# A change to a kernel

A Trainium2 kernel in Tile for eight cores. Each change is traced through the code before it is run; then its result is given, and at the end why.

## The inputs

From the reference program:

~~~python
kernel_name = 'mk_conv_preact_d2_conv_nchw384_a4d7be'
~~~

The reference program's inputs, by name, type and shape, before any split over the cores:

~~~text
x: bfloat16 [2, 384, 256, 256]
L0_conv_fft_filter: bfloat16 [384, 8, 5]
L0_conv_w_in: bfloat16 [384, 384]
L0_conv_w_dw: bfloat16 [384, 1, 3, 3]
L0_conv_w_out: bfloat16 [384, 192]
L1_conv_alpha_detail: bfloat16 [1, 384, 1, 1]
~~~

## The kernel

This version passes the check below. Parts that the changes do not touch are left out, as marked.

~~~python
from collections import deque
import numpy as np
import ml_dtypes
from concourse import mybir
import concourse.bass as bass
from concourse.libnrt import fabric_of, logical_to_physical_core_id, PhysicalAddress
from concourse.kernels.custom_comms.mesh import tile_mesh_alltoall_device, tile_mesh_allgather_device
BF = mybir.dt.bfloat16
FP = mybir.dt.float32
ACT = mybir.ActivationFunctionType
ALU = mybir.AluOpType
AX = mybir.AxisListType
GR = [list(range(8))]
CH = 578
GD = 36
NCH = 4 * CH
# ... lines 17 to 39 left out
def _tables():
# ... lines 41 to 49 left out
    selc = np.zeros((64, 64, 128), np.float32)
# ... lines 51 to 55 left out
    pm = np.zeros((128, 2), np.float32)
# ... lines 57 to 59 left out
    seld = np.zeros((9, 128, 128), np.float32)
    selh = np.zeros((18, 128, 128), np.float32)
    for ro in range(8):
        for co in range(16):
            o = _px(ro, co)
            for dy in (-1, 0, 1):
                for dx in (-1, 0, 1):
# ... lines 67 to 71 left out
                    if r == -1 and 0 <= c < 16:
                        h, st = c, 16
                    elif r == 8 and 0 <= c < 16:
                        h, st = 32 + c, 16
                    elif c == -1 and 0 <= r < 8:
                        h, st = 64 + r, 8
                    elif c == 16 and 0 <= r < 8:
                        h, st = 80 + r, 8
                    else:
                        h, st = {(-1, -1): 96, (-1, 16): 98, (8, -1): 100, (8, 16): 102}[(r, c)], 1
                    selh[tap, o, h] = 1
                    selh[9 + tap, o, h + st] = 1
    t["seld"] = seld
    t["selh"] = selh
# ... lines 86 to 115 left out
    for i, (n, m) in enumerate(cfg):
# ... lines 117 to 121 left out
    gm = np.zeros((128, 3, 32), np.float32)
    gmt = np.zeros((32, 3, 128), np.float32)
    for b in range(3):
        for p in range(128):
            gm[p, b, (b * 128 + p) // 12] = 1.0 / 96
            gmt[(b * 128 + p) // 12, b, p] = 1
    t["gm"], t["gmt"] = gm, gmt
    return t
def kernel(tc, ins, outs):
    nc = tc.nc
    x, out = ins["x"], outs[0]
    filt, w_in = ins["L0_conv_fft_filter"], ins["L0_conv_w_in"]
    w_dw, w_out = ins["L0_conv_w_dw"], ins["L0_conv_w_out"]
    alpha = ins["L1_conv_alpha_detail"]
    pid = nc.partition_id()
# ... lines 137 to 139 left out
    d_pm = nc.inline_tensor(tb["pm"], "t_pm")
    d_b64 = nc.inline_tensor(tb["b64"], "t_b64")
    d_selc = nc.inline_tensor(bf(tb["selc"]), "t_selc")
    d_seld = nc.inline_tensor(bf(tb["seld"]), "t_seld")
    d_selh = nc.inline_tensor(bf(tb["selh"]), "t_selh")
    d_am = nc.inline_tensor(tb["amain"], "t_am")
    d_ah = nc.inline_tensor(tb["ahalo"], "t_ah")
    d_kcs = nc.inline_tensor(bf(tb["kcs"]), "t_kcs")
    d_khs = nc.inline_tensor(bf(tb["khs"]), "t_khs")
    d_eps = nc.inline_tensor(np.broadcast_to(tb["eps"][:, None, :], (8, 128, 1)).astype(np.float32), "t_eps")
    d_gm = nc.inline_tensor(tb["gm"], "t_gm")
    d_gmt = nc.inline_tensor(tb["gmt"], "t_gmt")
# ... lines 152 to 158 left out
    G_d = [[nc.dram_tensor(f"G_d{b}{h}", [128, 8, 768], BF) for h in range(2)] for b in range(2)]
    X_d = [[nc.dram_tensor(f"X_d{b}{h}", [128, 8, 1536], BF) for h in range(2)] for b in range(2)]
    dma = nc.sync.dma_start
    evn = [0]
    def evict(o, i, w=None):
        evn[0] += 1
        if (evn[0] & 1 if w is None else w):
# ... lines 166 to 172 stand in the diff
            return pp.tile([128, 2, 1024], BF, name="psb", tag="ps")
        ident = cst.tile([128, 128], BF, name="ident")
        ones = cst.tile([128, 128], FP, name="ones")
        epst = cst.tile([128, 1], FP, name="epst")
        sc1 = [cst.tile([128, 3, 2], FP, name=f"sc1_{b}") for b in range(2)]
        Xn = [cst.tile([128, 2 * GX + G4], BF, name=f"Xn{i}") for i in range(2)]
        H2 = [cst.tile([115, G4], BF, name=f"H2{i}") for i in range(2)]
        KM = [cst.tile([128, 384], BF, name=f"KM{i}") for i in range(2)]
        KH = [cst.tile([115, 384], BF, name=f"KH{i}") for i in range(2)]
        am = cst.tile([128, 128], FP, name="am")
        ah = cst.tile([115, 128], FP, name="ah")
        hot = cst.tile([115, 128], FP, name="hot")
        idf = cst.tile([128, 128], FP, name="idf")
        epsd = cst.tile([128, 1], FP, name="epsd")
        alb = cst.tile([4, 12], BF, name="alb")
# ... lines 188 to 203 stand in the diff
                    for j in range(self.nj):
                        nc.vector.bn_stats(out=self.st[:, k, q * self.nj + j, :], in_=t[:, k, j * 512:(j + 1) * 512])
            def gather(self):
                pool, st = self.pool, self.st
                mv = pool.tile([128, 3, 2], FP, name="mv", tag="mv", bufs=1)
                for k in range(3):
                    nc.vector.bn_aggr(out=mv[:, k, :], in_=st[:, k])
                sq = pool.tile([128, 3, 1], FP, name="sq", tag="sq", bufs=1)
                nc.vector.tensor_tensor(sq[:], mv[:, :, 0:1], mv[:, :, 0:1], ALU.mult)
                nc.vector.tensor_tensor(mv[:, :, 1:2], mv[:, :, 1:2], sq[:], ALU.add)
                self.every = pool.tile([128, 8, 6], FP, name="every", tag="every", bufs=1)
                tile_mesh_allgather_device(tc, self.every[:], mv[:].rearrange("p a b -> p (a b)"), "R p f -> S p R f", replica_groups=GR, stream="a")
            def finish(self):
                pool = self.pool
                tot = pool.tile([128, 6], FP, name="tot", tag="tot", bufs=1)
                nc.vector.tensor_reduce(tot[:], self.every[:].rearrange("p r f -> p f r"), AX.X, ALU.add)
                pt = ps()
                for k in range(3):
                    nc.tensor.matmul(pt[0:32, 0, 0:2], lhsT=gm[:, k, :], rhs=tot[:, 2 * k:2 * k + 2], start=(k == 0), stop=(k == 2))
                gs_ = pool.tile([32, 2], FP, name="gs_", tag="gs_", bufs=1)
                nc.vector.tensor_copy(gs_[:], pt[0:32, 0, 0:2])
                g2 = pool.tile([32, 2], FP, name="g2", tag="g2", bufs=1)
                nc.vector.tensor_tensor(g2[:, 0:1], gs_[:, 0:1], gs_[:, 0:1], ALU.mult)
                nc.vector.tensor_tensor(g2[:, 0:1], gs_[:, 1:2], g2[:, 0:1], ALU.subtract)
                nc.scalar.activation(g2[:, 1:2], g2[:, 0:1], ACT.Sqrt, bias=epst[0:32, :])
                nc.vector.reciprocal(gs_[:, 1:2], g2[:, 1:2])
                pt = ps()
                for k in range(3):
                    nc.tensor.matmul(pt[:, 0, 2 * k:2 * k + 2], lhsT=gmt[:, k, :], rhs=gs_[:], start=True, stop=True)
                nc.vector.tensor_copy(sc1[self.b][:].rearrange("p a b -> p (a b)"), pt[:, 0, 0:6])
        class L1:
            def __init__(self, lp, kp, nland):
                self.lp = lp
                self.xb = deque((Xn[i], H2[i]) for i in range(2))
                self.xi = {}
                self.look = 1
                self.done = 0
                self.land = [kp.tile([128, 7, 1024], BF, name=f"land{i}") for i in range(nland)]
                self.nl = 0
# ... lines 243 to 260 stand in the diff
                nc.vector.tensor_tensor(sq[:, 0:1], mv[:, 0:1], mv[:, 0:1], ALU.mult)
                nc.vector.tensor_tensor(mv[:, 1:2], mv[:, 1:2], sq[:, 0:1], ALU.add)
                pt = ps()
                nc.tensor.matmul(pt[:, 0, 0:2], lhsT=ones[:], rhs=mv[:], start=True, stop=True)
                nc.vector.tensor_copy(mv[:], pt[:, 0, 0:2])
                nc.vector.tensor_tensor(sq[:, 0:1], mv[:, 0:1], mv[:, 0:1], ALU.mult)
                nc.vector.tensor_tensor(sq[:, 0:1], mv[:, 1:2], sq[:, 0:1], ALU.subtract)
                nc.scalar.activation(sq[:, 1:2], sq[:, 0:1], ACT.Sqrt, bias=epst[:])
                nc.vector.reciprocal(sq[:, 2:3], sq[:, 1:2])
                nc.vector.tensor_scalar(sq[:, 3:4], sq[:, 1:2], -1.0, None, ALU.add)
                nc.vector.scalar_tensor_tensor(KM[n][:, 0:128], idf[:], sq[:, 3:4], am[:], ALU.mult, ALU.add)
                nc.vector.scalar_tensor_tensor(KH[n][:, 0:128], hot[:], mv[0:115, 0:1], ah[:], ALU.mult, ALU.add)
                self.grp[g] += [mv, sq]
            def norm(self, i):
                g, e = divmod(i, 3)
                Xc, mv, sq = self.grp[g]
                X, H = self.xi[i] = self.xb.popleft()
                xv = X[:, GX:GX + G4].rearrange("p (r c f) -> p r c f", c=4, f=32)
                for hf in range(2):
                    nc.vector.tensor_scalar(xv[:, 0:16, :, hf * 16:hf * 16 + 16], Xc[:, hf, :, e].rearrange("p r (c f) -> p r c f", c=4),
                                            mv[:, 0:1], sq[:, 2:3], ALU.subtract, ALU.mult)
                for h0, h1, src, sh in ((0, 32, X[96:128], -1), (32, 33, X[127:128], -129), (33, 34, X[112:113], 127),
                                        (64, 96, X[0:32], 1), (96, 97, X[15:16], -127), (97, 98, X[0:1], 129),
# ... lines 284 to 289 stand in the diff
            def outs(self):
# ... lines 291 to 297 stand in the diff
                bufs = self.xi.pop(i)
                self.xb.append(bufs)
# ... lines 300 to 306 stand in the diff
                        nc.tensor.matmul(pt[:, u, 0:384], lhsT=Hh[:, pc + u, :], rhs=KH[n][:], start=False, stop=True)
                    sq = lp.tile([128, 2, 256], BF, name="sqr", tag="sqr")
# ... lines 309 to 324 stand in the diff
                            rank = arm.logical % 8
                            if rank == 0:
                                cc.wait_entry_barrier(synchronizes=[ld[:]])
                                cc.wait_inc(cc.sems[0], INC_TOTAL, acquire=[ld[:]])
                                continue
                            l0 = arm.logical - rank
                            dphys = logical_to_physical_core_id(l0, arm.node_id_4)
                            pa0 = PhysicalAddress.from_phys(dphys, node_id=arm.node_id_4) if isinstance(dphys, int) else dphys
                            mask = fab.reachable_engines(arm.pa.rid, arm.pa.pnc // 2, pa0.rid, pa0.pnc // 2)
# ... lines 334 to 340 stand in the diff
                nc.gpsimd.memset(X[:], 0.0)
                nc.gpsimd.memset(H[:], 1.0)
# ... lines 343 to 367 stand in the diff
            Wm = wp.tile([128, 48, 128], BF, name="Wm")
            WH = wp.tile([128, 48, 128], BF, name="WH")
            WE = wp.tile([128, 48, 96], BF, name="WE")
            gm = wp.tile([128, 3, 32], FP, name="gm")
            gmt = wp.tile([32, 3, 128], FP, name="gmt")
# ... lines 373 to 383 stand in the diff
                dma2(out=ident[:], in_=d_id[:])
                for h in range(2):
                    sl = slice(24 * h, 24 * h + 24)
                    ch = bass.ds(pid * 24 + 192 * h, 24)
                    dma2(out=nat[sl, 0:40], in_=filt[ch, :, :].rearrange("a k l -> a (k l)"))
                    dma2(out=nat[sl, 96:105], in_=w_dw[ch, :, :, :].rearrange("a o k l -> a (o k l)"))
                    dma2(out=nat[sl, 64 + 9 * h:73 + 9 * h], in_=w_dw[ch, :, :, :].rearrange("a o k l -> a (o k l)"))
                b64 = pr.tile([40, 64], FP, name="b64")
                dma2(out=b64[:], in_=d_b64[:])
                selt = pr.tile([128, 128, 128], BF, name="selt")
                selc, selh, seld = selt[0:64, 0:64], selt[64:82], selt[96:105]
# ... lines 395 to 408 stand in the diff
                wtap = pr.tile([128, 48], BF, name="wtap")
                w18, w9 = wtap[64:82], wtap[96:105]
                nc.scalar.copy(FT[:], pb[0:40, 0, 0:48])
                nc.scalar.copy(w18, pb[64:82, 0, 0:48])
                nc.scalar.copy(w9, pb[96:105, 0, 0:48])
                pt = ps()
                nc.tensor.matmul(pt[0:64, 0, 0:48], lhsT=b64[:], rhs=FT[:], start=True, stop=True)
                hh = pr.tile([64, 48], BF, name="hh")
                nc.scalar.copy(hh[:], pt[0:64, 0, 0:48])
                wo2 = pr.tile([128, 3, 2, 96], BF, name="wo2")
                for k in range(3):
                    nc.scalar.copy(wo2[:, k].rearrange("p c (r i) -> p c r i", i=12), wo[:, k, :].rearrange("p (r c i) -> p c r i", c=2, i=12))
                for k in range(3):
                    pb = ps(BF)
                    for j in range(3):
                        nc.tensor.transpose(pb[:, 0, j * 128:(j + 1) * 128], wn[:, j, k * 128:(k + 1) * 128], ident[:])
                    wv = winT[:, k, :].rearrange("p (s a i) -> p s a i", a=2, i=4)
                    for a in range(2):
                        nc.scalar.copy(wv[:, :, a, :], pb[:, 0, a * 192:(a + 1) * 192].rearrange("p (s i) -> p s i", i=4))
                for k in range(3):
                    pb = ps(BF)
                    for cc in range(2):
                        nc.tensor.transpose(pb[0:96, 0, cc * 128:(cc + 1) * 128], wo2[:, k, cc, :], ident[:])
# ... lines 432 to 444 stand in the diff
                        nc.tensor.matmul(pt[:, q // 8, (q % 8) * 48:(q % 8) * 48 + 48], lhsT=selc[:, g * 16 + q, :], rhs=hh[:], start=True, stop=True)
                    for k in range(2):
                        for r2 in range(2):
# ... lines 448 to 457 stand in the diff
                    nc.gpsimd.tensor_copy(WE[:, cs, 16 * h:16 * h + 16], Csb[:, cs, 112:128])
                    nc.gpsimd.tensor_copy(WE[:, cs, 32 + 16 * h:48 + 16 * h], Csb[:, cs, 0:16])
                    nc.gpsimd.tensor_copy(WE[:, cs, 64 + 8 * h:72 + 8 * h], Csb[:, cs, 15:128:16])
                    nc.gpsimd.tensor_copy(WE[:, cs, 80 + 8 * h:88 + 8 * h], Csb[:, cs, 0:128:16])
                for g in range(6):
                    pt = ps()
                    for q in range(8):
                        j = g * 8 + q
                        nc.tensor.matmul(pt[:, q // 4, (q % 4) * 128:(q % 4) * 128 + 128], lhsT=Csb[:, j, :], rhs=Dsb[:, j, :], start=True, stop=True)
                    nc.scalar.copy(Wm[:, g * 8:(g + 1) * 8, :].rearrange("p (a c) o -> p a (c o)", a=2), pt[:])
                for q in range(8):
# ... lines 469 to 522 stand in the diff
                        dma(out=T[:, hf].rearrange("p r a f -> p r (a f)"), in_=T_d[self.b][hf][:, :, s * 256:(s + 1) * 256])
                    return T
# ... lines 525 to 530 stand in the diff
                        ov = Eb[0:96, GD + i * CH:GD + (i + 1) * CH].rearrange("p (c f) -> p c f", f=34)[:, 0:16, 0:32].rearrange("p c (h f) -> p h c f", h=2)
                        iv = pt[0:96, 0, :].rearrange("p (h c f) -> p h c f", h=2, c=16)
                        if i % 2:
                            nc.vector.tensor_copy(ov, iv)
                        else:
                            nc.scalar.copy(ov, iv)
# ... lines 537 to 543 stand in the diff
                    for i in range(4):
                        pt = ps()
                        hv = Hv[:, i, 0:16, 0:32].rearrange("p c (h f) -> p h c f", h=2)
                        for ab in range(2):
                            j = ab * 24 + s * 4 + i
                            nc.tensor.matmul(pt[:, ab, :], lhsT=Wm[:, j, :], rhs=T[:, :, :, ab * 4 + i, :], start=True, stop=False)
                            nc.tensor.matmul(pt[:, ab, :], lhsT=WH[:, j, :], rhs=hv, start=False, stop=True)
                        ga = lp.tile([128, 512], BF, name="ga", tag="ga")
                        nc.scalar.activation(ga[:], pt[:, 0, :], ACT.Gelu)
                        ci = (s % 3) * 4 + i
# ... lines 554 to 589 stand in the diff
                            nc.vector.tensor_copy(gc[:, k * 2:k * 2 + 2].rearrange("p u a c -> p u (a c)"),
# ... lines 591 to 601 stand in the diff
                                for blk in range(3):
                                    nc.tensor.matmul(pt[:, u, blk * 128:(blk + 1) * 128], lhsT=xr[:, blk, k, u * 128:u * 128 + 128], rhs=ident[:], start=(blk == 0), stop=False)
# ... lines 604 to 647 stand in the diff
INC_TOTAL = 3 * 16 + 4 * 8
~~~

## The check

Each version is built for the chip and then run in the instruction-level simulator with its race detector on. The run must end, and the outputs must be finite and agree with the reference within bounds. A version can fail by a data race, a semaphore race, a deadlock, NaN or inf, wrong values, a read of memory that it has not written, or a refusal by the build. The simulator fills memory that was never written with NaN and refuses most reads of bytes that still belong to an earlier tile. Tile gives a tile its slot at its first write; tiles of one tag take their slots in the order in which the code first writes them, while other ready work may be reordered; a deadlock over slots is found when the kernel is built.

## Change 1, to the kernel above

~~~diff
--- before.py
+++ after.py
@@ -166,7 +166,7 @@
             nc.scalar.copy(o, i)
         else:
             nc.vector.tensor_copy(o, i)
-    with tc.sbuf_pool(name="cst", bufs=1) as cst, tc.psum_pool(name="ps", bufs=4) as pp:
+    with tc.sbuf_pool(name="cst", bufs=1) as cst, tc.psum_pool(name="ps", bufs=4) as pp, tc.manual_schedule():
         def ps(dt=FP):
             if dt is FP:
                 return pp.tile([128, 2, 512], FP, name="ps", tag="ps")
@@ -188,16 +188,17 @@
         al4 = cst.tile([4, 12], FP, name="al4")
         sel4 = cst.tile([4, 128], FP, name="sel4")
         al = cst.tile([128, 12], FP, name="al")
-        def xload(t, b, q, n):
-            dma(out=t, in_=x[b, :, q * n:(q + 1) * n, :].rearrange("(k c) h w -> c k (h w)", c=128))
+        def xload(t, b, q, n, eng=nc.sync):
+            eng.dma_start(out=t, in_=x[b, :, q * n:(q + 1) * n, :].rearrange("(k c) h w -> c k (h w)", c=128))
         class GN1:
-            def __init__(self, b, pool, n, tag, bufs):
+            def __init__(self, b, pool, n, tag, bufs, eng):
+                self.eng = eng
                 self.b, self.pool, self.n, self.tag, self.bufs = b, pool, n, tag, bufs
                 self.nj = n * 32 // 512
                 self.st = pool.tile([128, 3, 16, 6], FP, name="st", tag="st", bufs=1)
             def load(self, q):
                 t = self.pool.tile([128, 3, self.n * 32], BF, name="xs", tag=self.tag, bufs=self.bufs)
-                xload(t[:], self.b, q, self.n)
+                xload(t[:], self.b, q, self.n, self.eng)
                 return t
             def step(self, q, t):
                 for k in range(3):
@@ -243,18 +244,21 @@
                 self.grp = {}
                 self.pend = []
             def load(self, g):
-                Xc = self.lp.tile([128, 2, 16, 3, 64], BF, name="Xc", tag="Xc", bufs=2)
+                Xc = self.lp.tile([128, 2, 16, 3, 64], BF, name="Xc", tag="Xc", bufs=1)
                 for hf in range(2):
                     dma(out=Xc[:, hf].rearrange("p (r k) c f -> p r (k c f)", k=2), in_=X_d[g // 4][hf][:, :, (g % 4) * 384:(g % 4 + 1) * 384])
                 self.grp[g] = [Xc]
+            def bn(self, g, part):
+                Xc = self.grp[g][0]
+                if part == 0:
+                    self.st = self.lp.tile([128, 12, 6], FP, name="st1", tag="st1")
+                fl = Xc[:].rearrange("p h r e f -> p (h r e f)")
+                for j in range(part * 3, part * 3 + 3):
+                    nc.vector.bn_stats(out=self.st[:, j, :], in_=fl[:, j * 512:(j + 1) * 512])
             def stat(self, g):
                 lp = self.lp
                 n = g % 2
-                Xc = self.grp[g][0]
-                st = lp.tile([128, 12, 6], FP, name="st1", tag="st1")
-                fl = Xc[:].rearrange("p h r e f -> p (h r e f)")
-                for j in range(12):
-                    nc.vector.bn_stats(out=st[:, j, :], in_=fl[:, j * 512:(j + 1) * 512])
+                st = self.st
                 mv = lp.tile([128, 2], FP, name="mv1", tag="mv1")
                 nc.vector.bn_aggr(out=mv[:], in_=st[:])
                 sq = lp.tile([128, 4], FP, name="sq1", tag="sq1")
@@ -284,6 +288,8 @@
                                         (34, 42, X[14:128:16], -128), (42, 50, X[15:128:16], -128),
                                         (98, 106, X[0:128:16], 128), (106, 114, X[1:128:16], 128)):
                     dma(out=H[h0:h1, :], in_=src[:, GX + sh:GX + sh + G4])
+            def mask(self, i):
+                H = self.xi[i][1]
                 hm = H[:].rearrange("p (a f) -> p a f", f=32)
                 nc.vector.memset(hm[0:34, :, 0:1], 0.0)
                 nc.vector.memset(hm[64:98, :, 31:32], 0.0)
@@ -291,7 +297,7 @@
                 for f in self.pend:
                     f()
                 self.pend = []
-            def rnd(self, i):
+            def rnd(self, i, aux):
                 b, lp = i // 12, self.lp
                 n = (i // 3) % 2
                 ri = i % 12
@@ -300,7 +306,7 @@
                 X = bufs[0][:, GX:GX + G4].rearrange("p (r f) -> p r f", f=128)
                 Hh = bufs[1][:].rearrange("p (r f) -> p r f", f=128)
                 ot = lp.tile([128, 8, 16, 16], BF, name="ot", tag="ot")
-                for pc in range(0, 16, 2):
+                def front(pc):
                     pt = ps()
                     for u in range(2):
                         nc.tensor.matmul(pt[:, u, 0:384], lhsT=X[:, pc + u, :], rhs=KM[n][:], start=True, stop=False)
@@ -309,16 +315,30 @@
                     nc.scalar.activation(sq[:], pt[:, :, 128:384], ACT.Square)
                     dt = lp.tile([128, 2, 128], BF, name="det", tag="det")
                     nc.vector.tensor_tensor(dt[:], sq[:, :, 0:128], sq[:, :, 128:256], ALU.add)
+                    return pt, dt, pc
+                def back(pt, dt, pc):
                     nc.scalar.activation(dt[:], dt[:], ACT.Sqrt, bias=epsd[:])
                     for u in range(2):
                         nc.vector.scalar_tensor_tensor(ot[:, :, pc + u, :], dt[:, u].rearrange("p (r c) -> p r c", c=16), al[:, ri:ri + 1],
                                                        pt[:, u, 0:128].rearrange("p (r c) -> p r c", c=16), ALU.mult, ALU.add)
-                self.outs()
+                prev = None
+                for pc in range(0, 16, 2):
+                    cur = front(pc)
+                    if aux:
+                        aux.pop(0)()
+                    if prev:
+                        back(*prev)
+                    prev = cur
+                    if pc < 14:
+                        yield
+                back(*prev)
+                for f in aux:
+                    f()
+                if i + 1 < 24:
+                    self.mask(i + 1)
                 for h in range(2):
                     ld = self.land[self.nl % len(self.land)]
                     self.nl += 1
-                    if h and len(self.land) == 1:
-                        self.outs()
                     src = ot[:, h * 4:h * 4 + 4].rearrange("p r a c -> p (r a c)")
                     with tc.collective(replica_groups=GR, shared_outs=[ld[:]], sems=1, stream=f"g{self.nl % 2}", alternate_barrier_sems=True) as cc:
                         for arm in tc.SwitchCoreId([mybir.EngineType.Pool], n=128):
@@ -334,7 +354,10 @@
                             cc.remote_dma(ld[:, rank - 1, :], src, remote_sem=cc.sems[0], pid=pa0.pnc, routing_id=pa0.rid, dma_engine_mask=mask)
                     ov = out[b].rearrange("(s k) (p r) w -> s k p (r w)", k=48, r=8)[1:8, 4 * ri:4 * ri + 4, :, h * 1024:(h + 1) * 1024]
                     self.pend.append(lambda ov=ov, ld=ld: nc.gpsimd.dma_start(out=ov.rearrange("s k p f -> (k p) s f"), in_=ld[:], cond=(pid == 0)))
+                self.outs()
                 self.pend.append(lambda: nc.gpsimd.dma_start(out=out[b, 4 * ri:4 * ri + 4].rearrange("c (p r) w -> (c p) (r w)", r=8), in_=ot[:].rearrange("p r a c -> p (r a c)"), cond=(pid == 0)))
+                self.outs()
+                yield
             def addx(self, pool):
                 X = pool.tile([128, 2 * GX + G4], BF, name="Xn2")
                 H = pool.tile([115, G4], BF, name="H22")
@@ -343,25 +366,30 @@
                 self.xb.appendleft((X, H))
                 self.look = 2
             def prep(self, upto):
+                tasks = []
                 while self.done <= min(upto, 23):
-                    if self.done % 3 == 0:
-                        self.stat(self.done // 3)
-                    self.norm(self.done)
-                    if self.done % 3 == 0 and self.done < 21 and self.done // 3 != 3:
-                        self.load(self.done // 3 + 1)
+                    j = self.done
+                    g = j // 3
+                    if j % 3 == 0:
+                        tasks += [lambda p=p, g=g: self.bn(g, p) for p in range(4)]
+                        tasks.append(lambda g=g: self.stat(g))
+                    tasks.append(lambda j=j: self.norm(j))
+                    if j % 3 == 2 and g < 7 and g != 3:
+                        tasks.append(lambda g=g: self.load(g + 1))
                     self.done += 1
+                return tasks
             def steps(self):
                 self.load(0)
                 yield
-                self.prep(0)
-                yield
+                for t in self.prep(0):
+                    t()
+                    yield
+                self.mask(0)
                 for i in range(24):
+                    aux = self.prep(i + self.look)
                     if i == 9:
-                        self.load(4)
-                    self.prep(i + self.look)
-                    self.rnd(i)
-                    yield
-                self.outs()
+                        aux.append(lambda: self.load(4))
+                    yield from self.rnd(i, aux)
         with tc.sbuf_pool(name="l0w", bufs=1) as wp:
             winT = wp.tile([128, 3, 384], BF, name="winT")
             woutT = wp.tile([96, 2, 384], BF, name="woutT")
@@ -373,11 +401,10 @@
             Es = [wp.tile([128, 2 * GD + NCH], BF, name=f"Eb{i}") for i in range(2)]
             Hb = [wp.tile([128, NCH], BF, name=f"Hb{i}") for i in range(2)]
             with tc.sbuf_pool(name="prep", bufs=1) as pr, tc.sbuf_pool(name="gnp", bufs=3) as gp:
-                gn = GN1(0, gp, 32, "xs", 3)
+                gn = GN1(0, gp, 32, "xs", 3, nc.sync)
                 xs = [gn.load(q) for q in range(3)]
                 nc.vector.memset(epst[:], 1e-5)
                 nc.vector.memset(ones[:], 1.0 / 128)
-                nc.gpsimd.memset(WE[:], 0.0)
                 nat = pr.tile([48, 128], BF, name="nat")
                 nc.vector.memset(nat[:], 0.0)
                 dma2 = nc.scalar.dma_start
@@ -395,14 +422,16 @@
                 pm = pr.tile([128, 2], FP, name="pm")
                 wn = pr.tile([128, 3, 384], BF, name="wn")
                 wo = pr.tile([128, 3, 192], BF, name="wo")
-                dma2(out=wn[:], in_=w_in[:, :].rearrange("(k c) d -> c k d", c=128))
-                dma2(out=wo[:], in_=w_out[:, :].rearrange("(k c) d -> c k d", c=128))
                 dma2(out=pm[:], in_=d_pm[:])
-                dma2(out=selc, in_=d_selc[:])
-                dma2(out=seld, in_=d_seld[:])
-                dma2(out=selh, in_=d_selh[:])
-                dma2(out=gm[:], in_=d_gm[:])
-                dma2(out=gmt[:], in_=d_gmt[:])
+                dma3 = nc.gpsimd.dma_start
+                dma3(out=selc, in_=d_selc[:])
+                dma3(out=wn[:], in_=w_in[:, :].rearrange("(k c) d -> c k d", c=128))
+                dma3(out=seld, in_=d_seld[:])
+                dma3(out=wo[:], in_=w_out[:, :].rearrange("(k c) d -> c k d", c=128))
+                dma3(out=selh, in_=d_selh[:])
+                dma3(out=gm[:], in_=d_gm[:])
+                dma3(out=gmt[:], in_=d_gmt[:])
+                nc.gpsimd.memset(WE[:], 0.0)
                 pb = ps(BF)
                 nc.tensor.transpose(pb[:, 0, 0:48], nat[:], ident[0:48, 0:48])
                 FT = pr.tile([40, 48], FP, name="FT")
@@ -432,13 +461,13 @@
                     nc.scalar.copy(woutT[:, :, k * 128:(k + 1) * 128], pb[0:96, 0, 0:256].rearrange("p (c o) -> p c o", c=2))
                 Csb = pr.tile([128, 48, 128], BF, name="Csb")
                 Dsb = pr.tile([128, 48, 128], BF, name="Dsb")
-                def table(sel, rhs, dst, dve=0):
+                def table(sel, rhs, dst):
                     for g in range(8):
                         pt = ps()
                         for q in range(16):
                             nc.tensor.matmul(pt[:, q // 8, (q % 8) * 48:(q % 8) * 48 + 48], lhsT=sel[:, g * 16 + q, :], rhs=rhs, start=True, stop=True)
-                        evict(dst[:, :, g * 16:g * 16 + 16].rearrange("p c (h o) -> p h o c", h=2),
-                              pt[:, :, 0:384].rearrange("p h (o c) -> p h o c", c=48), g % 4 >= dve)
+                        nc.scalar.copy(dst[:, :, g * 16:g * 16 + 16].rearrange("p c (h o) -> p h o c", h=2),
+                                       pt[:, :, 0:384].rearrange("p h (o c) -> p h o c", c=48))
                 for g in range(4):
                     pt = ps()
                     for q in range(16):
@@ -448,10 +477,7 @@
                             o = (g * 2 + r2) * 16 + k * 8
                             iv = pt[:, r2, 0:384].rearrange("p (o c) -> p o c", c=48)
                             ov = Csb[:, :, o:o + 8].rearrange("p c o -> p o c")
-                            if r2:
-                                nc.vector.tensor_scalar(ov, iv, pm[:, k:k + 1], None, ALU.mult)
-                            else:
-                                nc.scalar.mul(ov, iv, pm[:, k:k + 1])
+                            nc.scalar.mul(ov, iv, pm[:, k:k + 1])
                 table(seld, w9, Dsb)
                 for h in range(2):
                     cs = slice(24 * h, 24 * h + 24)
@@ -469,54 +495,65 @@
                     if q + 3 < 8:
                         xs.append(gn.load(q + 3))
                     gn.step(q, xs[q])
+                table(selh, w18, WH)
+                for i in range(2):
+                    nc.gpsimd.memset(Hb[i][:], 0.0)
+                    nc.gpsimd.memset(Es[i][:], 0.0)
                 gn.gather()
-                table(selh, w18, WH, 2)
                 gn.finish()
                 for o, i_ in ((am, d_am), (ah, d_ah), (hot, d_hot), (idf, d_idf), (sel4, d_s4)):
-                    dma(out=o[:], in_=i_[:])
-                dma(out=epsd[:], in_=d_eps[bass.ds(pid, 1), :, :].rearrange("a p f -> (a p) f"))
-                dma(out=alb[:], in_=alpha[:, :, :, :].rearrange("a (g c) h w -> c (a h w g)", c=4))
+                    dma3(out=o[:], in_=i_[:])
+                dma3(out=epsd[:], in_=d_eps[bass.ds(pid, 1), :, :].rearrange("a p f -> (a p) f"))
+                dma3(out=alb[:], in_=alpha[:, :, :, :].rearrange("a (g c) h w -> c (a h w g)", c=4))
                 for i in range(2):
-                    dma(out=KM[i][:, 128:384], in_=d_kcs[bass.ds(pid, 1), :, :].rearrange("a p f -> (a p) f"))
-                    dma(out=KH[i][:, 128:384], in_=d_khs[bass.ds(pid, 1), :, :].rearrange("a p f -> (a p) f"))
+                    dma3(out=KM[i][:, 128:384], in_=d_kcs[bass.ds(pid, 1), :, :].rearrange("a p f -> (a p) f"))
+                    dma3(out=KH[i][:, 128:384], in_=d_khs[bass.ds(pid, 1), :, :].rearrange("a p f -> (a p) f"))
                     nc.gpsimd.memset(Xn[i][:], 0.0)
                     nc.gpsimd.memset(H2[i][:], 1.0)
-                    nc.gpsimd.memset(Hb[i][:], 0.0)
-                    nc.gpsimd.memset(Es[i][:], 0.0)
-                nc.vector.tensor_copy(al4[:], alb[:])
-                pt = ps()
-                nc.tensor.matmul(pt[:, 0, 0:12], lhsT=sel4[:], rhs=al4[:], start=True, stop=True)
-                nc.vector.tensor_copy(al[:], pt[:, 0, 0:12])
             class L0:
-                def __init__(self, b, lp, ngt, gstag, nt, nxc, nbig):
-                    self.b, self.lp, self.ngt, self.gstag, self.nt, self.nxc, self.nbig = b, lp, ngt, gstag, nt, nxc, nbig
+                def __init__(self, b, lp, ngt, nt, nxc, nbig, hq):
+                    self.hq = hq
+                    self.b, self.lp, self.ngt, self.nt, self.nxc, self.nbig = b, lp, ngt, nt, nxc, nbig
                 def a2a(self, dst, src):
                     tile_mesh_alltoall_device(tc, dst[:], src[:], "R p S f -> S p R f", replica_groups=GR, stream="a")
+                def xc_load(self, q):
+                    xc = self.lp.tile([128, 3, 512], BF, name="xc", tag="xc", bufs=self.nxc)
+                    xload(xc[:], self.b, q, 16)
+                    return xc
                 def in_conv(self):
                     b, lp = self.b, self.lp
-                    nxt = None
+                    xcs = [self.xc_load(q) for q in range(self.nxc)]
+                    def relay(q):
+                        xc = xcs[q]
+                        xr = lp.tile([128, 3, 2, 256], BF, name="xr", tag="xr")
+                        for blk in range(3):
+                            nc.vector.tensor_scalar(xr[:, blk].rearrange("p k (h c) -> p k h c", c=16),
+                                                    xc[:, blk].rearrange("p (h k w) -> p k h w", k=2, w=16),
+                                                    sc1[b][:, blk, 0:1], sc1[b][:, blk, 1:2], ALU.subtract, ALU.mult)
+                        if q + self.nxc < 16:
+                            xcs.append(self.xc_load(q + self.nxc))
+                        return xr
+                    nxt = relay(0)
                     for q in range(16):
                         hf, q8 = divmod(q, 8)
                         if q8 == 0:
                             tl = lp.tile([128, 8, 1536], BF, name="tl", tag="big", bufs=self.nbig)
                             tlv = tl[:].rearrange("p s (j f) -> p (s j) f", f=32)
-                        xc = lp.tile([128, 3, 512], BF, name="xc", tag="xc", bufs=self.nxc)
-                        xload(xc[:], b, q, 16)
-                        xr = lp.tile([128, 3, 2, 256], BF, name="xr", tag="xr")
-                        for blk in range(3):
-                            nc.vector.tensor_scalar(xr[:, blk].rearrange("p k (h c) -> p k h c", c=16),
-                                                    xc[:, blk].rearrange("p (h k w) -> p k h w", k=2, w=16),
-                                                    sc1[b][:, blk, 0:1], sc1[b][:, blk, 1:2], ALU.subtract, ALU.mult)
+                        xr = nxt
                         for k in range(2):
                             pt = ps()
                             for u in range(2):
                                 for blk in range(3):
                                     nc.tensor.matmul(pt[:, u, 0:384], lhsT=xr[:, blk, k, u * 128:u * 128 + 128], rhs=winT[:, blk, :], start=(blk == 0), stop=(blk == 2))
+                            if k == 0 and q < 15:
+                                nxt = relay(q + 1)
                             f0 = k * 16 + q8 * 2
                             evict(tlv[:, :, f0:f0 + 2].rearrange("p j f -> p f j"), pt[:, :, 0:384])
+                            if k == 0:
+                                yield 1.2
                         if q8 == 7:
                             self.a2a(T_d[b][hf], tl)
-                        yield
+                        yield 1.2
                 def tload(self, s):
                     T = self.lp.tile([128, 2, 8, 8, 32], BF, name="T", tag="T", bufs=self.nt)
                     for hf in range(2):
@@ -525,6 +562,8 @@
                 def estage(self, s, T):
                     H, Eb = Hb[s % 2], Es[s % 2]
                     for i in range(4):
+                        if i == 2:
+                            yield 1.1
                         pt = ps()
                         for ab in range(2):
                             nc.tensor.matmul(pt[0:96, 0, :], lhsT=WE[:, ab * 24 + s * 4 + i, :], rhs=T[:, :, :, ab * 4 + i, :], start=(ab == 0), stop=(ab == 1))
@@ -537,7 +576,8 @@
                     for h0, h1, src, sh in ((0, 32, Eb[0:32], -1), (32, 64, Eb[32:64], 1), (64, 80, Eb[64:80], -34), (80, 96, Eb[80:96], 34),
                                             (96, 98, Eb[15:32:16], -35), (98, 100, Eb[0:17:16], 33),
                                             (100, 102, Eb[47:64:16], -33), (102, 104, Eb[32:49:16], 35)):
-                        nc.scalar.dma_start(out=H[h0:h1, :], in_=src[:, GD + sh:GD + sh + NCH])
+                        self.hq.dma_start(out=H[h0:h1, :], in_=src[:, GD + sh:GD + sh + NCH])
+                    yield 1.1
                 def zstage(self, s, T, gt):
                     lp = self.lp
                     Hv = Hb[s % 2][:].rearrange("p (a c f) -> p a c f", a=4, f=34)
@@ -554,36 +594,40 @@
                         ov = gt[:].rearrange("p d (h c f) -> p c h d f", h=2, c=12)[:, ci]
                         nc.vector.tensor_tensor(ov, pt[:, 1, :].rearrange("p (h d f) -> p h d f", h=2, d=8),
                                                 ga[:].rearrange("p (h d f) -> p h d f", h=2, d=8), ALU.mult)
+                        yield 1.1
                 def spec(self):
                     Ts = {i: self.tload(i) for i in range(self.nt)}
-                    self.estage(0, Ts[0])
+                    yield from self.estage(0, Ts[0])
                     for s in range(6):
                         if s < 5:
-                            self.estage(s + 1, Ts[s + 1])
+                            yield from self.estage(s + 1, Ts[s + 1])
                         if s % 3 == 0:
                             gt = self.lp.tile([128, 8, 768], BF, name="gt", tag="gt", bufs=self.ngt)
-                        self.zstage(s, Ts.pop(s), gt)
+                        yield from self.zstage(s, Ts.pop(s), gt)
                         if s + self.nt < 6:
                             Ts[s + self.nt] = self.tload(s + self.nt)
                         if s % 3 == 2:
                             self.a2a(G_d[self.b][s // 3], gt)
-                        yield
                 def out_conv(self):
                     b, lp = self.b, self.lp
-                    for q in range(16):
+                    xcs = [self.xc_load(q) for q in range(self.nxc)]
+                    gsd = {}
+                    def gload(hf):
+                        gsd[hf] = gs = lp.tile([128, 2, 96, 32], BF, name="gs", tag="gt", bufs=self.ngt)
+                        for cc in range(2):
+                            dma(out=gs[:, cc].rearrange("p (r c) f -> p r (c f)", c=12), in_=G_d[b][cc][:, :, hf * 384:(hf + 1) * 384])
+                    def front(q):
                         hf, q8 = divmod(q, 8)
-                        if q8 == 0:
-                            gs = lp.tile([128, 2, 96, 32], BF, name="gs", tag=self.gstag, bufs=self.ngt if self.gstag == "gt" else 1)
-                            for cc in range(2):
-                                dma(out=gs[:, cc].rearrange("p (r c) f -> p r (c f)", c=12), in_=G_d[b][cc][:, :, hf * 384:(hf + 1) * 384])
-                            xl = lp.tile([128, 8, 1536], BF, name="xl", tag="big", bufs=self.nbig)
-                            xlv = xl[:].rearrange("p s (g k c f) -> p (s g) k c f", g=4, k=2, c=12)
-                        xc = lp.tile([128, 3, 512], BF, name="xc", tag="xc", bufs=self.nxc)
-                        xload(xc[:], b, q, 16)
+                        if q8 == 0 and hf not in gsd:
+                            gload(hf)
+                        gs = gsd[hf]
+                        xc = xcs[q]
                         xr = lp.tile([128, 3, 2, 256], BF, name="xr", tag="xr")
                         for blk in range(3):
                             nc.vector.tensor_copy(xr[:, blk].rearrange("p k (h c) -> p k h c", c=16),
                                                   xc[:, blk].rearrange("p (h k w) -> p k h w", k=2, w=16))
+                        if q + self.nxc < 16:
+                            xcs.append(self.xc_load(q + self.nxc))
                         gc = lp.tile([128, 4, 2, 96], BF, name="gc", tag="gc")
                         for k in range(2):
                             f0 = k * 16 + q8 * 2
@@ -591,11 +635,23 @@
                                                   gs[:].rearrange("p a c f -> p f (a c)")[:, f0:f0 + 2])
                         pb = ps(BF)
                         for v in range(4):
-                            k, u = divmod(v, 2)
                             for cc in range(2):
                                 nc.tensor.transpose(pb[0:96, 0, (v * 2 + cc) * 128:(v * 2 + cc + 1) * 128], gc[:, v, cc, :], ident[:])
                         gT = lp.tile([96, 8, 128], BF, name="gT", tag="gT")
                         evict(gT[:].rearrange("p a b -> p (a b)"), pb[0:96, 0, :])
+                        if q8 == 0 and hf == 0 and self.ngt > 1:
+                            gload(1)
+                        return xr, gT
+                    nxt = front(0)
+                    for q in range(16):
+                        hf, q8 = divmod(q, 8)
+                        if q8 == 0:
+                            xl = lp.tile([128, 8, 1536], BF, name="xl", tag="big", bufs=self.nbig)
+                            xlv = xl[:].rearrange("p s (g k c f) -> p (s g) k c f", g=4, k=2, c=12)
+                        xr, gT = nxt
+                        if q < 15:
+                            nxt = front(q + 1)
+                        yield .8
                         for k in range(2):
                             pt = ps()
                             for u in range(2):
@@ -604,44 +660,64 @@
                                 for cc in range(2):
                                     nc.tensor.matmul(pt[:, u, 0:384], lhsT=gT[:, (k * 2 + u) * 2 + cc, :], rhs=woutT[:, cc, :], start=False, stop=(cc == 1))
                             for u in range(2):
-                                evict(xlv[:, :, k, :, q8 * 2 + u], pt[:, u, 0:384].rearrange("p (s c) -> p s c", c=12))
+                                evict(xlv[:, :, k, :, q8 * 2 + u], pt[:, u, 0:384].rearrange("p (s c) -> p s c", c=12), u)
+                            if k == 0:
+                                yield .9
                         if q8 == 7:
                             self.a2a(X_d[b][hf], xl)
-                        yield
+                        yield .9
             with tc.sbuf_pool(name="l0a", bufs=2) as lp:
-                l0 = L0(0, lp, 2, "gt", 3, 3, 2)
-                for _ in l0.in_conv():
-                    pass
-                gn = GN1(1, lp, 16, "xs", 1)
+                l0 = L0(0, lp, 2, 3, 4, 2, nc.scalar)
+                gn = GN1(1, lp, 16, "xc", 4, nc.gpsimd)
+                xs = []
+                for n, _ in enumerate(l0.in_conv()):
+                    if n >= 29:
+                        if len(xs) < 2:
+                            xs.append(gn.load(len(xs)))
                 q = 0
-                for s, _ in enumerate(l0.spec()):
-                    for _ in range(3 if s < 4 else 2):
-                        gn.step(q, gn.load(q))
+                for n, _ in enumerate(l0.spec()):
+                    if n % 3 == 2 and q < 14:
+                        gn.step(q, xs[q])
                         q += 1
-                assert q == 16
-                gn.gather()
-                for s, _ in enumerate(l0.out_conv()):
-                    if s == 7:
+                        if len(xs) < 16:
+                            xs.append(gn.load(len(xs)))
+                for n, _ in enumerate(l0.out_conv()):
+                    if q < 16 and n > 2:
+                        gn.step(q, xs[q])
+                        q += 1
+                        if len(xs) < 16:
+                            xs.append(gn.load(len(xs)))
+                        if q == 16:
+                            gn.gather()
+                    elif n == 30:
                         gn.finish()
+                nc.vector.tensor_copy(al4[:], alb[:])
+                pt = ps()
+                nc.tensor.matmul(pt[:, 0, 0:12], lhsT=sel4[:], rhs=al4[:], start=True, stop=True)
+                nc.vector.tensor_copy(al[:], pt[:, 0, 0:12])
             with tc.sbuf_pool(name="l1", bufs=2) as lp1, tc.sbuf_pool(name="l1k", bufs=1) as kp:
-                l1 = L1(lp1, kp, 1)
+                l1 = L1(lp1, kp, 2)
                 B = l1.steps()
                 with tc.sbuf_pool(name="l0b", bufs=2) as lp:
-                    l0 = L0(1, lp, 1, "gt", 2, 2, 1)
-                    def l0steps():
-                        yield from l0.in_conv()
-                        yield from l0.spec()
-                        yield from l0.out_conv()
-                    lead, total = 6, 11
-                    done = 0
-                    for n, _ in enumerate(l0steps()):
-                        want = (n - lead) * total // (37 - lead) if n >= lead else 0
-                        while done < want:
+                    l0 = L0(1, lp, 1, 2, 2, 1, nc.scalar)
+                    state = [0.0, 0]
+                    rate = 9 * 8 / 135.0
+                    def run(gen):
+                        for c in gen:
+                            state[0] += c
+                            while state[1] < (state[0] - 18) * rate:
+                                next(B)
+                                state[1] += 1
+                    def gap(n):
+                        for _ in range(n):
                             next(B)
-                            done += 1
+                    run(l0.in_conv())
+                    gap(8)
+                    run(l0.spec())
+                    gap(8)
+                    run(l0.out_conv())
                 with tc.sbuf_pool(name="l1x", bufs=1) as xp:
                     l1.land += [xp.tile([128, 7, 1024], BF, name=f"landx{i}") for i in range(3)]
-                    l1.nl = 1
                     l1.addx(xp)
                     for _ in B:
                         pass
~~~

### Trace

1. The hunks in order.
- `tc.manual_schedule()` is added around the kernel.
- `xload` and `GN1` take an issuing engine.
- `L1.load`: tag `Xc` goes from 2 slots to 1. `bn` is split out of `stat` and `mask` out of `norm`.
- `rnd` becomes a generator with `front`/`back`, holding `ps` and `det` tiles over a yield. `outs()` moves to the end of the round.
- `prep` returns tasks; `steps` threads them into rounds.
- Constants move to `nc.gpsimd` DMAs; the `WE`, `Hb` and `Es` memsets move; table copies go to ScalarE.
- `L0`: loads of `xc` run `nxc` ahead; `relay` and `front` run one trip ahead; yields carry costs.
- Driver for b=0: `GN1(1, lp, 16, "xc", 4, nc.gpsimd)` shares tag `xc` with `L0`'s loads, and steps are interleaved by yield count.
- Driver for b=1: `run`, `gap`, `nland` 2, `l1.nl = 1` dropped.

2. Setup moves. `selc`, `wn`, `seld`, `wo`, `selh`, `gm`, `gmt` are still written before their first readers in the code. No printed load changes shape. `alb` and `sel4` are loaded before the moved `tensor_copy(al4[:], alb[:])`, and `al` is first read in `back`, after that. `nc.scalar.mul(ov, iv, pm[:, k:k + 1])` reads PSUM, which ScalarE may do, and the same call form stood before. The `WE`, `Hb`, `Es` memsets still precede the writes into them. This hunk closes.

3. `Xc` with one slot. `load(g + 1)` is appended after `norm(j)` with `j % 3 == 2`, the last reader of group g. The exception is `load(4)`, appended at i = 9: does `norm(11)` still come later? With `look` 1, `prep(10)` would leave `norm(11)` for i = 10, and `load(4)` would wait on a later reader. So the number of rounds before `addx` matters.

4. Count of `next(B)` before `addx`. Costs: `in_conv` 32 × 1.2 = 38.4; `spec` 36 × 1.1 = 39.6; `out_conv` 16 × 2.6 = 41.6; total 119.6. (119.6 − 18) × 72/135 = 54.19, so `state[1]` ends at 55; the gaps add 16, giving 71. One step is `load(0)`, six are the tasks of `prep(0)`, and each round yields 7 + 1 = 8. 71 − 7 = 64, exactly rounds 0 to 7. `addx` then sets `look = 2` before i = 8; at i = 8 `prep(10)` gives j = 9, 10, and at i = 9 `prep(11)` gives `norm(11)` ahead of `load(4)`. `out_conv` for b = 1 has also been traced by then, so `X_d[1]` is written. Closed by the count.

5. `xb` rotation. Before i = 8, `xi[8]` is buffer 0 and `xb` is [1]; `appendleft` gives [new, 1]. Round 8 appends 0; `norm(9)` takes new, `norm(10)` takes 1. Round 9 appends new; `norm(11)` takes 0, already used up by round 8. No round's live X is overwritten. `mask(i + 1)` follows the tasks that include `norm(i + 1)`.

6. `rnd` tiles. `det` has 2 slots: prev and cur are live, and the older one was read in `back`. For `ps`, prev and cur plus one in `stat` is 3 of 4 slots; while prev is held, L0 uses and frees its tiles. Slots come from the free pool, so a held prev does not block. `KM[n]` is written for group g while group g − 1 reads the other index.

7. `land`: two tiles are used per round, the outs of both are flushed in `outs()` at the round's end, and later the list has 5. The order of reuse is in the code, and the accesses are tracked. Closed.

8. `GN1(0)`: `load(q + 3)` stands before `gn.step(q, xs[q])` with 3 slots. Load 3 on SP waits for the read of `xs[0]`, which is on VectorE and needs only `xs[0]`. No cycle across engines.

9. Tag `xc` in `in_conv`, b = 0, 4 slots. `relay(q)` reads `xcs[q]` before loading q + 4. `relay(15)` runs at q = 14, k = 0, before yield n = 28. `gn.load` runs at n = 29 and 30: two tiles, slots free.

10. `spec`: 36 yields, n = 0..35; `n % 3 == 2` holds 12 times. Each time one `gn.step` and one load: q ends at 12 and `len(xs)` at 14. So `xs[12]` and `xs[13]` are loaded and unread when `out_conv` starts. The guard `q < 14` never bites.

11. `out_conv` starts with `xcs = [self.xc_load(q) for q in range(self.nxc)]`, four tiles of the same tag. Slots: `xs[12]`, `xs[13]`, xc0, xc1 fill all 4. What frees a slot for xc2 and xc3? `gn.step(12)` comes only at n = 3, after `front(0)`, `front(1)` and `front(2)`. The other release is `front`'s read.

12. Queue orders if code order is kept per engine, as `manual_schedule` names.
- SP: xc0, xc1, xc2, xc3, then `gload(0)`'s two DMAs of `gs`.
- VectorE: `front(0)`'s `tensor_copy(xr...)` reading xc0, then the `gc` copies reading `gs`, then `front(1)`'s copies reading xc1.

The read of xc0 frees a slot, and xc2 is loaded. xc3 then needs the read of xc1 or of `xs[12]`. Both stand on VectorE behind the `gc` copies, which wait for `gs`. `gs` is loaded on SP behind xc3. The Trainium skill says a DMA's semaphore wait happens on the issuing sequencer before dispatch, so a waiting xc3 holds back `gs`. The cycle is xc3 → read of xc1 → `gc` → `gs` → xc3.

13. Does another slot become free? `gs` uses tag `gt`, and no other tile sits in tag `xc`. If slots were handed out by rotation instead, xc2 would need `xs[12]`, worse still. Only if the builder still moved the `gs` DMA ahead of xc3 would the cycle open: `gs` has its own slot (`ngt` 2) and depends only on the a2a. What `manual_schedule` does lies outside the printed lines; its name points to code order.

14. b = 1: `gn` is absent, `nxc` 2, and `xc` loads follow reads. `gt` with one slot: `gload(1)` in `front(8)` follows the last `gs` read in `front(7)`. `big` with one slot: the a2a precedes the next tile. All in order.

15. Space: `land` adds 14336 bytes, `Xc` drops 12288, other tags barely move; the total cannot be formed from the printed lines.

16. Weighing. Data orders, rotations and counts close. The one fault is the tag `xc`, where two unread statistics tiles meet four preloads in 4 slots, with `gs` queued on SP behind the blocked load. In code order this is certain, and slot cycles are found at build. The forecast is a deadlock, with a pass left open if the schedule is still free to reorder SP's DMAs.

Verdict before the run: it deadlocks (chance of passing: 36 in 100).

### Result

The version deadlocked.

~~~text
concourse.bass_interp.DeadlockException: Deadlock detected!
Tile xc_1591 (needed by I-1592, InstDMACopy from kernel.py::192) is waiting for a slot of tag 'xc' (without tag= or offset=, a tile's tag is its name) of pool 'l0a' (bufs=4); all of that tag's slots are held by xc_1587, xc_1589, xs_1548, xs_1577.
If the tiles on a line above must be live at the same time, raise bufs= for their tag or give some of them another tag.
Core 0, ins I-1594, InstDMACopy from kernel.py::618 deadlocked waiting for instruction I-1592, InstDMACopy from kernel.py::192 to start in instruction I-1594
Core 0, ins I-1595, InstDMACopy from kernel.py::618 deadlocked waiting for instruction I-1594, InstDMACopy from kernel.py::618 to start in instruction I-1595
Core 0, ins I-1601, InstDMACopy from kernel.py::192 deadlocked waiting for instruction I-1592, InstDMACopy from kernel.py::192 to start in instruction I-1601
Core 0, ins I-1601, InstDMACopy from kernel.py::192 deadlocked waiting for instruction I-1595, InstDMACopy from kernel.py::618 to start in instruction I-1601
Core 0, ins I-1603, InstTensorCopy from kernel.py::634 deadlocked waiting for instruction I-1595, InstDMACopy from kernel.py::618 to complete in instruction I-1603
Core 0, ins I-1603, InstTensorCopy from kernel.py::634 deadlocked waiting for instruction I-1594, InstDMACopy from kernel.py::618 to complete in instruction I-1603
Core 0, ins I-1604, InstTensorCopy from kernel.py::634 deadlocked waiting for instruction I-1603, InstTensorCopy from kernel.py::634 to start in instruction I-1604
Core 0, ins I-1606, InstMatmult from kernel.py::639 deadlocked waiting for instruction I-1603, Ins
~~~

## Trying a fix

Steps 10 to 12 found it: xc_1591 is xc3, kept out of tag 'xc' by xs_1548, xs_1577, xc_1587 and xc_1589, and I-1594 and I-1595 load `gs` behind I-1592. With two statistics tiles unread, `out_conv` may hold only two `xc` tiles.

~~~diff
--- before.py
+++ after.py
@@ -611,5 +611,5 @@
                 def out_conv(self):
                     b, lp = self.b, self.lp
-                    xcs = [self.xc_load(q) for q in range(self.nxc)]
+                    xcs = [self.xc_load(q) for q in range(2)]
                     gsd = {}
                     def gload(hf):
@@ -627,6 +627,6 @@
                             nc.vector.tensor_copy(xr[:, blk].rearrange("p k (h c) -> p k h c", c=16),
                                                   xc[:, blk].rearrange("p (h k w) -> p k h w", k=2, w=16))
-                        if q + self.nxc < 16:
-                            xcs.append(self.xc_load(q + self.nxc))
+                        if q + 2 < 16:
+                            xcs.append(self.xc_load(q + 2))
                         gc = lp.tile([128, 4, 2, 96], BF, name="gc", tag="gc")
                         for k in range(2):
~~~

Two `xc` and two `xs` tiles fill the four slots, and every later load of either kind follows a read that frees one, so code order holds no cycle. Moving only `gload(0)` forward would leave `gn.step(14)` short of a slot. The patch adds no SBUF bytes, and b = 1 already has `nxc` 2. The risk left is a second fault hidden in the interleaved L1 rounds or their space, which outweighs any doubt about this tag. Chance of passing: 72 in 100.

The patched version passed the check.

The run confirms that two loads ahead in `out_conv` cure the fault for the check; the patched version was not run on a chip. It gives up two of the four tiles that `out_conv` loaded ahead for b = 0, while `in_conv` keeps four and b = 1 is unchanged. tag of two slots for `GN1(1, ...)` is another place, if `xc` gives up two of its four slots for it. No run tested the forecast's claim about moving only `gload(0)`.

## Why change 1 failed

Under `manual_schedule`, a load that waits for a slot holds back the instructions behind it on its queue, as I-1594 waits for I-1592 to start. So each preload needs a slot that is free, or that is freed by reads which do not themselves wait for those held instructions. The read may stand later in the code: xc2 got the slot that the read of xc0 freed, while xc3 needed a read that waits for `gs`.

Before the change, the statistics tiles had their own tag, `"xs"`, and `gn.step(q, gn.load(q))` stepped each right after its load. `out_conv` loaded each `xc` tile just before its copies.

On a chip. The build stops while the instructions are being ordered, so no program exists and nothing reaches a chip.

The trace in hindsight. The forecast was right. Step 12 decided it, with the counts of steps 10 and 11. Recounted: 12 steps in `spec` and 14 loads by its end (2 before it, 12 in it), 71 calls of `next(B)`, and `front(2)` before n = 3 all hold.

Steps 12 and 13 rested on a guess that `manual_schedule` keeps code order; I-1594 waiting for I-1592 to start settles that doubt for these loads. Step 13's way out, `gs` ahead of the fourth preload, opens only that cycle. Its "Only if" is too strong: the reads of xc1 placed ahead of the `gc` copies on VectorE would open that cycle too. Counted in code order, five reads free a slot before `gn.step(14)`, and five `xc` tiles take those slots ahead of `xs[14]`.

The parts closed in steps 3 to 9 lie outside the repair, and the patched version keeps those lines. Of the lines of step 14 the patch edits the `xc` preload in `out_conv`, but for b = 1 `nxc` is 2, so the loads there stay the same.

To carry over. When interleaved work is moved onto a tag that another stage preloads, count the tiles still unread at the moment of the preload. Then check whether the reads that would free a slot wait, directly or through the order of their engine, for an instruction queued after the blocked load.
